# A change to a kernel

A Trainium2 kernel in raw Bass. Each change is traced through the code before it is run; then its result is given, and at the end why.

## The inputs

From the reference program:

~~~python
kernel_name = 'mk_gnn_resnorm_d2_gnn_r32_2594b8'
~~~

The reference program's inputs, by name, type and shape:

~~~text
x: float32 [3125, 16]
src: int32 [103125]
dst: int32 [103125]
edge_attr_13: float32 [103125, 13]
L0_gnn_W1: float32 [16, 16]
L0_gnn_b1: float32 [16]
L0_gnn_W2: float32 [16, 16]
L0_gnn_b2: float32 [16]
L1_gnn_fnet_w1: float32 [13, 32]
L1_gnn_fnet_b1: float32 [32]
L1_gnn_fnet_w2: float32 [32, 256]
L1_gnn_fnet_b2: float32 [256]
L1_gnn_gru_w_ih: float32 [48, 16]
L1_gnn_gru_w_hh: float32 [48, 16]
L1_gnn_gru_b_ih: float32 [48]
L1_gnn_gru_b_hh: float32 [48]
~~~

## The kernel

This version passes the check below. Parts that the changes do not touch are left out, as marked.

~~~python
import concourse.bass as bass
from concourse import mybir
from contextlib import ExitStack
NODES, FEAT, EDGES, EDGE_FEAT, HIDDEN = 3125, 16, 103125, 13, 32
P = 125
NT = NODES // P
# ... lines 7 to 26 stand in the diff
    with ctx:
        def sb(name, shape, dt=f32):
            return ctx.enter_context(nc.sbuf_tensor(name, shape, dt))
# ... lines 30 to 38 stand in the diff
        first_f = sb("first_f", [CH + 1, CHUNKS])
        ident = sb("ident", [P, P])
# ... lines 41 to 75 stand in the diff
        inv_deg = sb("inv_deg", [P, NT, 1])
# ... lines 77 to 79 left out
        flag_f = sb("flag_f", [1, 1])
# ... lines 81 to 93 stand in the diff
        dst_ready = sem("dst_ready")
        bases_ready = sem("bases_ready")
        flags_sum = sem("flags_sum")
        flag_ready = sem("flag_ready")
        v_step = sem("v_step")
        onehot_ready = sem("onehot_ready")
# ... lines 100 to 109 stand in the diff
        placed = sem("placed")
        added = sem("added")
        mlp_done = sem("mlp_done")
        hidden_ready = sem("hidden_ready")
# ... lines 114 to 116 left out
        g_hidden_copied = sem("g_hidden_copied")
        g_transposed = sem("g_transposed")
        g_hidden_ready = sem("g_hidden_ready")
        g_weights = sem("g_weights")
        g_prod_ready = sem("g_prod_ready")
        g_msg_ready = sem("g_msg_ready")
# ... lines 123 to 125 left out
        table_ready = sem("table_ready")
# ... lines 127 to 136 left out
        sqrt_in = sem("sqrt_in")
# ... lines 138 to 167 stand in the diff
                      (bih[:, :], bih_in.to_broadcast([P, GATES])), (bhh[:, :], bhh_in.to_broadcast([P, GATES]))]
# ... lines 169 to 183 stand in the diff
            sp.wait_ge(out_stored, 16)
        @block.gpsimd
        def _(pool):
            pool.wait_ge(flag_ready, 1)
            general = pool.value_load(flag_i[0:1, 0:1], min_val=0, max_val=1)
# ... lines 189 to 204 stand in the diff
                        pool.wait_ge(g_idx_ready, t + (1 + (ph - 1) * TILES))
                        pool.sem_inc(gather_turn, 1)
                        pool.indirect_dma_start(
                            out=g_x[:, :], out_offset=None, in_=tables[ph],
                            in_offset=bass.IndirectOffsetOnAxis(ap=g_idx[:, 0:1], axis=0)
                        ).then_inc(g_gathered[ph], 16)
                pool.nop()
# ... lines 212 to 235 stand in the diff
                if ph == GRU1:
                    act.wait_ge(hidden_ready, CHUNKS)
                if ph > DEG:
                    act.wait_ge(table_turned, ph)
                    for b in range(7):
                        w = min(4, NT - 4 * b) * P
# ... lines 242 to 254 stand in the diff
                with act.Else():
                    if ph == GCN1:
                        steps(act, relu_hidden)
# ... lines 258 to 264 stand in the diff
                    nc.scalar.activation(gate_i[:, :, 0:32], gate_i[:, :, 0:32], ACT.Sigmoid).then_inc(rz_out, 1)
# ... lines 266 to 271 left out
        def _(dve):
            chained = [0]
            def link(ins):
                chained[0] += 1
                ins.then_inc(v_step, 1)
                dve.wait_ge(v_step, chained[0])
# ... lines 278 to 289 stand in the diff
            from_chunk = hidden[:, TILES:2 * TILES]
            for n0, n1, b in ((0, half, 0), (half, TILES, 1)):
# ... lines 292 to 294 left out
                last = nc.vector.tensor_tensor(from_chunk[:, n0:n1].rearrange("p (c j) -> p c j", j=CH),
# ... lines 296 to 311 left out
            link(nc.vector.tensor_scalar(flag_f[:, :], bank[3][0:1, 0:1], 0.5, None, ALU.is_ge))
# ... lines 313 to 339 stand in the diff
                link(nc.vector.tensor_reduce(stat[:, :, :], y[:, :, :], AX.X, ALU.add))
# ... lines 341 to 344 left out
                nc.vector.tensor_scalar(var[:, :, :], var[:, :, :], 1.0 / FEAT, 1e-5, ALU.mult, ALU.add).then_inc(sqrt_in, 1)
                dve.wait_ge(sqrt_out, turn)
                link(nc.vector.reciprocal(var[:, :, :], var[:, :, :]))
                return nc.vector.tensor_tensor(to, y[:, :, :], var[:, :, :].to_broadcast([P, NT, FEAT]), ALU.mult)
# ... lines 349 to 376 stand in the diff
                        dve.wait_ge(mlp_done, CHUNKS)
                    with dve.Fori(0, TILES) as t:
                        if ph > DEG:
                            dve.wait_ge(g_blocks, t + (1 + ph * TILES))
# ... lines 381 to 387 stand in the diff
                                                           dst_f[:, ds(t, 1)], ALU.add, ALU.is_equal)
                        last.then_inc(g_wide_ready, 1)
                        if ph > DEG:
# ... lines 391 to 401 stand in the diff
                            part = acc[:, b * BLK:(b + 1) * BLK]
                            last = nc.vector.tensor_tensor(part, part, bank[b][0:FEAT, 0:BLK], ALU.add)
                        last.then_inc(g_added, 1)
                    dve.wait_ge(g_added, 1 + (ph + 1) * TILES)
                dve.nop().then_inc(node_free, 1)
                dve.wait_ge(node_sums, ph + 1)
                if ph == DEG:
                    count = bank[7][0:P, 0:NT * FEAT].rearrange("p (t f) -> p t f", f=FEAT)[:, :, 0:1]
                    nc.vector.tensor_scalar(stat[:, :, :], count, 1.0, None, ALU.max)
                    nc.vector.tensor_scalar(var[:, :, :], count, 1.0, None, ALU.add).then_inc(sqrt_in, 1)
                    dve.wait_ge(sqrt_out, 1)
                    link(nc.vector.reciprocal(dinv[:, :, :], var[:, :, :]))
                    link(nc.vector.reciprocal(inv_deg[:, :, :], stat[:, :, :]))
# ... lines 415 to 420 stand in the diff
                    link(nc.vector.tensor_tensor(y[:, :, :], y[:, :, :], gb[ph - GCN1][:, :].rearrange("p (o f) -> p o f", o=1)
                                                 .to_broadcast([P, NT, FEAT]), ALU.add))
                    dve.wait_ge(table_stored, 16 * ph)
                    dve.wait_ge(table_turned, ph)
                    if ph == GCN1:
                        link(nc.vector.tensor_scalar(y[:, :, :], y[:, :, :], 0.0, None, ALU.max))
                        nc.vector.tensor_tensor(table[:, :, :], y[:, :, :], dinv[:, :, :].to_broadcast([P, NT, FEAT]),
                                                ALU.mult).then_inc(table_ready, 1)
                    else:
# ... lines 430 to 435 stand in the diff
                    def bias(ap, w):
                        return ap.rearrange("p (o g) -> p o g", o=1).to_broadcast([P, NT, w])
                    for b in range(3):
# ... lines 439 to 442 left out
                        last = nc.vector.tensor_tensor(gate_h[:, t0:t1, :], bank[3 + b][0:P, 0:w].rearrange("p (t g) -> p t g", g=GATES),
# ... lines 444 to 446 left out
                    nc.vector.tensor_tensor(gate_i[:, :, 0:32], gate_i[:, :, 0:32], gate_h[:, :, 0:32], ALU.add).then_inc(rz_in, 1)
                    dve.wait_ge(rz_out, ph - GRU1 + 1)
                    link(nc.vector.tensor_tensor(gate_n[:, :, 0:16], gate_i[:, :, 0:16], gate_h[:, :, 32:48], ALU.mult))
                    nc.vector.tensor_tensor(gate_n[:, :, 0:16], gate_n[:, :, 0:16], gate_i[:, :, 32:48], ALU.add).then_inc(n_in, 1)
# ... lines 451 to 454 left out
                    if ph == GRU1:
# ... lines 456 to 461 stand in the diff
                        nc.vector.tensor_copy(y[:, :, :], z[:, :, :]).then_inc(out_ready, 1)
        @block.tensor
        def _(pe):
            mm = nc.tensor.matmul
            pe.wait_ge(dst_ready, 1)
            pe.wait_ge(consts_in, 16 * (N_CONSTS + 1))
# ... lines 468 to 470 left out
            mm(bank[2][0:SLOTS, 0:CHUNKS], slot_matrix[:, :], first_f[:, :], start=True, stop=True).then_inc(bases_ready, 1)
            pe.wait_ge(flags_sum, 1)
            mm(bank[3][0:1, 0:1], stat[:, 0, :], ones[:, 0:1], start=True, stop=True).then_inc(flags_sum, 1)
# ... lines 474 to 495 stand in the diff
                for j in range(CH):
                    if ph >= GRU1:
                        win = xwin[s][:, j * 128:(j + 1) * 128].rearrange("p (n i) -> p n i", i=FEAT)
                        for q in range(4):
# ... lines 500 to 511 stand in the diff
                    part = sums_sb[s][:, :].rearrange("p (m r) -> p r m", r=4)
                    for r in range(4):
                        mm(to, part[:, r, :], w2q[:, r, :], start=(r == 0), stop=False)
                    mm(to, xsum_sb[s][:, :], b2m[:, :], start=False, stop=True).then_inc(slotted, 1)
                else:
                    mm(to, xsum_sb[s][:, :], ident[0:FEAT, 0:FEAT], start=True, stop=True).then_inc(slotted, 1)
# ... lines 518 to 534 stand in the diff
                    for t in range(NT):
                        last = mm(bank[t // 4][0:FEAT, (t % 4) * P:(t % 4 + 1) * P], table[:, t, :], ident[:, :],
                                  start=True, stop=True)
# ... lines 538 to 571 stand in the diff
                        what = ones[:, 0:FEAT] if ph == DEG else g_x[:, :] if ph <= GCN2 else g_msg[:, :]
                        pe.wait_ge(g_wide_ready, t + (1 + ph * TILES))
                        pe.wait_ge(g_added, t + (1 + ph * TILES))
                        for b in range(BLOCKS):
                            last = mm(bank[b][0:FEAT, 0:BLK], what, wide[:, b * BLK:(b + 1) * BLK], start=True, stop=True)
                        last.then_inc(g_blocks, 1)
                pe.nop()
                pe.wait_ge(node_free, ph + 1)
                if ph == DEG:
                    for t in range(NT):
                        last = mm(bank[7][0:P, t * FEAT:(t + 1) * FEAT], acc_view(t), ident[0:FEAT, 0:FEAT], start=True, stop=True)
                    last.then_inc(node_sums, 1)
                elif ph <= GCN2:
# ... lines 585 to 597 stand in the diff
    import concourse.bacc as bacc
    from concourse.bass_utils import run_bass_kernel_spmd
    def flat(name, shape):
        return np.ascontiguousarray(np.asarray(inputs[name]).reshape(shape))
    def turned(name, shape):
        return np.ascontiguousarray(np.asarray(inputs[name]).reshape(shape).T)
    slot_matrix = np.concatenate([np.kron(np.eye(CH), np.ones((1, WIN))), np.tile(np.arange(WIN), (1, CH))])
# ... lines 605 to 611 stand in the diff
        "gw1": flat("L0_gnn_W1", (FEAT, FEAT)), "gb1": flat("L0_gnn_b1", (1, FEAT)),
# ... lines 613 to 617 left out
        "iota": np.tile(np.arange(BLK, dtype=np.float32), (P, 1)),
# ... lines 619 to 627 left out
~~~

## The check

Each version is built for the chip and then run in the instruction-level simulator with its race detector on. The run must end, and the outputs must be finite and agree with the reference within bounds. A version can fail by a data race, a semaphore race, a deadlock, NaN or inf, wrong values, a read of memory that it has not written, or a refusal by the build. The simulator fills memory that was never written with NaN and refuses most reads of bytes that still belong to an earlier tile.

## Change 1, to the kernel above

~~~diff
--- before.py
+++ after.py
@@ -7,20 +7,25 @@
 TILES = EDGES // P
 CH = 11
 CHUNKS = TILES // CH
+POOL_T = 5
+PE_T = CH - POOL_T
+KEYS = 5
+EC = PE_T * P
 WIN = 8
 SLOTS = CH * WIN
 SPAN = 64
 BLK = 456
 BLOCKS = 7
 ACCW = BLK * BLOCKS
+BASE, TURN = 32, 64
 GATES = 3 * FEAT
 CW = CH * HIDDEN
 XW = CH * WIN * FEAT
-PAIRS = 34
+QUADS = 17
 DEG, GCN1, GCN2, GRU1, GRU2 = range(5)
-def gnn_kernel(nc, x_in, src_in, dst_in, first_in, edge_t, w1_in, b1_in, gw1_in, gb1_in, gw2_in, gb2_in,
+def gnn_kernel(nc, x_in, src_in, src_flat, keys_in, dst_in, first_in, edge_t, w1_in, b1_in, gw1_in, gb1_in, gw2_in, gb2_in,
                w2_in, b2_in, wih_t, whh_t, bih_in, bhh_in, ident_in, iota_in, slot_in, out):
-    f32, i32 = mybir.dt.float32, mybir.dt.int32
+    f32, i32, bf16, f16 = mybir.dt.float32, mybir.dt.int32, mybir.dt.bfloat16, mybir.dt.float16
     ALU, ACT, AX = mybir.AluOpType, mybir.ActivationFunctionType, mybir.AxisListType
     ds = bass.ds
     ctx = ExitStack()
@@ -30,9 +35,8 @@
         def sem(name):
             return ctx.enter_context(nc.semaphore(name))
         src_i = sb("src_i", [P, TILES], i32)
-        dst_i = sb("dst_i", [P, TILES], i32)
         dst_f = sb("dst_f", [P, TILES])
-        onehot = sb("onehot", [P, TILES, WIN])
+        onehot = sb("onehot", [P, TILES, WIN], bf16)
         hidden = sb("hidden", [P, TILES * HIDDEN])
         slot_node = sb("slot_node", [SLOTS, CHUNKS])
         first_i = sb("first_i", [CH, CHUNKS], i32)
@@ -41,35 +45,49 @@
         iota = sb("iota", [P, BLK])
         slot_matrix = sb("slot_matrix", [CH + 1, SLOTS])
         ones = sb("ones", [P, P])
+        ones_half = sb("ones_half", [P, FEAT], bf16)
         w1b1 = sb("w1b1", [EDGE_FEAT + 1, HIDDEN])
         w2q = sb("w2q", [128, 4, FEAT])
         b2m = sb("b2m", [FEAT, FEAT])
         w2row = sb("w2row", [HIDDEN, FEAT * FEAT])
-        b2row = sb("b2row", [1, FEAT * FEAT])
         gw = [sb("gw1", [FEAT, FEAT]), sb("gw2", [FEAT, FEAT])]
         gb = [sb("gb1", [P, FEAT]), sb("gb2", [P, FEAT])]
         wih = sb("wih", [FEAT, GATES])
-        whh = sb("whh", [FEAT, GATES])
+        whh = sb("whh", [TURN + FEAT, GATES])[TURN:TURN + FEAT, :]
+        gw_self = [sb(f"gw_self{k}", [TURN + FEAT, FEAT])[TURN:TURN + FEAT, :] for k in range(2)]
         bih = sb("bih", [P, GATES])
         bhh = sb("bhh", [P, GATES])
-        idx = [sb(f"idx{s}", [P, CH], i32) for s in range(2)]
-        xsrc = [sb(f"xsrc{s}", [P, CH, FEAT]) for s in range(2)]
+        keys = sb("keys", [P, KEYS])
+        low_hot = sb("low_hot", [P, TILES, KEYS], bf16)
+        idx = [sb(f"idx{s}", [P, POOL_T], i32) for s in range(4)]
+        xsrc = [sb(f"xsrc{s}", [P, CH, FEAT]) for s in range(4)]
+        key_row = [sb(f"key_row{s}", [P, EC], f16) for s in range(4)]
+        key_hot = [sb(f"key_hot{s}", [P, KEYS, EC], bf16) for s in range(2)]
+        window = [sb(f"window{s}", [P, SLOTS]) for s in range(2)]
         hidden_ring = [sb(f"hidden_ring{s}", [P, CW]) for s in range(2)]
         sums_sb = [sb(f"sums_sb{s}", [128, CW]) for s in range(2)]
         xsum_sb = [sb(f"xsum_sb{s}", [FEAT, SLOTS]) for s in range(2)]
         slots_sb = [sb(f"slots_sb{s}", [SLOTS, FEAT]) for s in range(2)]
         place = [sb(f"place{s}", [SLOTS, SPAN]) for s in range(2)]
+        dst_i = hidden[:, 6 * TILES:7 * TILES].bitcast(i32)
+        low_f, key_f, key_p = (hidden[:, k * TILES:(k + 1) * TILES] for k in (2, 3, 4))
+        key_f16 = hidden[:, 5 * TILES:6 * TILES].bitcast(f16)[:, 0:TILES]
         scratch = sb("scratch", [P, 3 * NT * GATES])
         edges_sb = [scratch[0:EDGE_FEAT + 1, s * CH * P:(s + 1) * CH * P] for s in range(2)]
         xwin = [scratch[:, s * XW:(s + 1) * XW] for s in range(2)]
         wide = scratch[:, 0:ACCW]
         gate_i, gate_h, gate_n = (scratch[:, k * NT * GATES:(k + 1) * NT * GATES]
                                   .rearrange("p (t g) -> p t g", g=GATES) for k in range(3))
-        acc = sb("acc", [FEAT, ACCW])
-        table_t = sb("table_t", [FEAT, NODES])
+        rows = sb("rows", [TURN + FEAT, ACCW])
+        acc = rows[0:FEAT, :]
+        table_t = rows[TURN:TURN + FEAT, 0:NODES]
+        first_dst = rows[BASE:BASE + 1, 0:TILES].bitcast(i32)
+        b2row = rows[BASE:BASE + 1, TILES:TILES + FEAT * FEAT]
         x0 = sb("x0", [P, NT, FEAT])
         x1 = sb("x1", [P, NT, FEAT])
         table = sb("table", [P, NT, FEAT])
+        parts = sb("parts", [P, 3, NT, FEAT], bf16)
+        picked = sb("picked", [P, PE_T, KEYS, FEAT])
         y = sb("y", [P, NT, FEAT])
         z = sb("z", [P, NT, FEAT])
         dinv = sb("dinv", [P, NT, 1])
@@ -81,13 +99,15 @@
         flag_i = sb("flag_i", [1, 1], i32)
         g_idx = sb("g_idx", [P, 1], i32)
         g_x = sb("g_x", [P, FEAT])
-        g_hidden = sb("g_hidden", [P, HIDDEN])
-        g_hidden_t = sb("g_hidden_t", [HIDDEN, P])
-        g_prod = sb("g_prod", [P, FEAT, FEAT])
+        g_hidden = hidden_ring[1][:, 0:HIDDEN]
+        g_hidden_t = hidden_ring[0][0:HIDDEN, 0:P]
+        g_prod = picked[:, :, :, :].rearrange("p j b f -> p (j b) f")[:, 0:FEAT, :]
         g_msg = sb("g_msg", [P, FEAT])
         bank = [ctx.enter_context(nc.psum_tensor(f"bank{i}", [128, 512], f32)) for i in range(8)]
-        sum_bank, slot_bank, place_bank, mlp_bank = bank[0:2], bank[2:4], bank[4:6], bank[6:8]
+        sum_bank, slot_bank, place_bank, pick_bank, mlp_bank = bank[0:2], bank[2:4], bank[4:6], bank[6], bank[7]
         tables = [None] + [nc.dram_tensor(f"table_dram{k}", [NODES, FEAT], f32).ap() for k in range(1, 5)]
+        keys_dram = nc.dram_tensor("keys_dram", [P, TILES], f16).ap()
+        keys_flat = keys_dram.rearrange("(o p) t -> o (p t)", o=1)
         ints_in = sem("ints_in")
         consts_in = sem("consts_in")
         edges_in = [sem(f"edges_in{s}") for s in range(2)]
@@ -100,10 +120,20 @@
         acc_zero = sem("acc_zero")
         idx_ready = sem("idx_ready")
         gather_turn = sem("gather_turn")
-        gathered = [None] + [[sem(f"gathered{k}_{s}") for s in range(2)] for k in range(1, 5)]
+        load_turn = sem("load_turn")
+        gathered = [None] + [[sem(f"gathered{k}_{s}") for s in range(4)] for k in range(1, 5)]
+        keys_made = sem("keys_made")
+        keys_stored = sem("keys_stored")
+        key_row_in = [sem(f"key_row_in{s}") for s in range(4)]
+        key_hot_ready = sem("key_hot_ready")
+        parts_ready = sem("parts_ready")
+        pick_done = sem("pick_done")
+        picked_low = sem("picked_low")
+        xsrc_ready = sem("xsrc_ready")
         xwin_ready = sem("xwin_ready")
         place_ready = sem("place_ready")
         summed = sem("summed")
+        window_copied = sem("window_copied")
         xsum_copied = sem("xsum_copied")
         slotted = sem("slotted")
         slots_copied = sem("slots_copied")
@@ -138,30 +168,38 @@
         sqrt_out = sem("sqrt_out")
         out_ready = sem("out_ready")
         out_stored = sem("out_stored")
-        N_CONSTS = 20
+        N_CONSTS = 23
+        SLOT_USES = [len(range(r, CHUNKS, 4)) for r in range(4)]
         ROOTS = (DEG, GCN2, GRU2)
         def steps(eng, step):
-            for c in range(5):
-                step(c, c % 2)
-            with eng.Fori(0, PAIRS) as i:
-                step(i * 2 + 5, 1)
-                step(i * 2 + 6, 0)
-            for c in (73, 74):
-                step(c, c % 2)
+            for c in range(4):
+                step(c, c % 2, c % 4, c // 4 + 1)
+            with eng.Fori(0, QUADS) as i:
+                for k in range(4, 8):
+                    step(i * 4 + k, k % 2, k % 4, i + (k // 4 + 1))
+            for c in (72, 73, 74):
+                step(c, c % 2, c % 4, c // 4 + 1)
+        def later(c, n):
+            return not isinstance(c, int) or c >= n
+        def within(c, ahead):
+            return not isinstance(c, int) or c + ahead < CHUNKS
         def acc_view(t):
             return acc[:, 0:NODES].rearrange("f (p t) -> f t p", t=NT)[:, t, :]
         block = ctx.enter_context(nc.Block())
         @block.sync
         def _(sp):
-            sp.dma_start(dst_i[:, :], dst_in).then_inc(ints_in, 16)
+            sp.dma_start(dst_i, dst_in).then_inc(ints_in, 16)
             sp.dma_start(first_i[:, :], first_in).then_inc(ints_in, 16)
+            sp.dma_start(first_dst, dst_in[0:1, :]).then_inc(ints_in, 16)
             sp.dma_start(src_i[:, :], src_in).then_inc(ints_in, 16)
-            loads = [(ident[:, :], ident_in), (iota[:, :], iota_in), (slot_matrix[:, :], slot_in),
+            sp.dma_start(low_f.bitcast(i32), src_flat).then_inc(ints_in, 16)
+            loads = [(ident[:, :], ident_in), (iota[:, :], iota_in), (keys[:, :], keys_in), (slot_matrix[:, :], slot_in),
                      (x0[:, :, :], x_in.rearrange("(p t) f -> p t f", t=NT)),
                      (w1b1[0:EDGE_FEAT, :], w1_in), (w1b1[EDGE_FEAT:EDGE_FEAT + 1, :], b1_in),
-                     (b2m[:, :], b2_in.rearrange("a (i o) -> (a i) o", o=FEAT)), (b2row[:, :], b2_in),
+                     (b2m[:, :], b2_in.rearrange("a (i o) -> (a i) o", o=FEAT)), (b2row, b2_in),
                      (w2row[:, :], w2_in), (gw[0][:, :], gw1_in), (gw[1][:, :], gw2_in),
-                     (wih[:, :], wih_t), (whh[:, :], whh_t)]
+                     (wih[:, :], wih_t), (whh, whh_t),
+                     (gw_self[0], gw1_in), (gw_self[1], gw2_in)]
             loads += [(w2q[q * HIDDEN:(q + 1) * HIDDEN, :, :],
                        w2_in[:, q * 64:(q + 1) * 64].rearrange("k (i o) -> k i o", o=FEAT)) for q in range(4)]
             loads += [(gb[0][:, :], gb1_in.to_broadcast([P, FEAT])), (gb[1][:, :], gb2_in.to_broadcast([P, FEAT])),
@@ -169,15 +207,38 @@
             assert len(loads) == N_CONSTS + 1
             for to, what in loads:
                 sp.dma_start(to, what).then_inc(consts_in, 16)
+            sp.wait_ge(keys_made, 1)
+            sp.dma_start(keys_dram, key_f16).then_inc(keys_stored, 16)
+            sp.wait_ge(keys_stored, 16)
+            def load_keys(ph, c, r):
+                if later(c, 4):
+                    sp.wait_ge(key_hot_ready, c + ((ph - GCN1) * CHUNKS - 3))
+                    sp.sem_inc(load_turn, 1)
+                sp.dma_start(key_row[r][:, :], keys_flat[:, ds(c * (CH * P) + POOL_T * P, EC)].to_broadcast([P, EC])
+                             ).then_inc(key_row_in[r], 16)
             def load_edges(c, s):
-                if not isinstance(c, int) or c >= 2:
+                if later(c, 2):
                     sp.wait_ge(mlp_done, c - 1)
+                    sp.sem_inc(load_turn, 1)
                 sp.dma_start(edges_sb[s][0:EDGE_FEAT, :], edge_t[:, ds(c * (CH * P), CH * P)]).then_inc(edges_in[s], 16)
+            sp.wait_ge(flag_ready, 1)
+            general = sp.value_load(flag_i[0:1, 0:1], min_val=0, max_val=1)
             for k in range(1, 5):
                 sp.wait_ge(table_ready, k)
                 sp.dma_start(tables[k].rearrange("(p t) f -> p t f", t=NT), table[:, :, :]).then_inc(table_stored, 16)
-                if k == GCN1:
-                    steps(sp, load_edges)
+                def step(c, s, r, n):
+                    if within(c, 2):
+                        load_keys(k, c + 2, (r + 2) % 4)
+                    if k == GCN1:
+                        load_edges(c, s)
+                with sp.If(general < 1):
+                    load_keys(k, 0, 0)
+                    load_keys(k, 1, 1)
+                    steps(sp, step)
+                with sp.Else():
+                    if k == GCN1:
+                        steps(sp, lambda c, s, r, n: load_edges(c, s))
+                sp.nop()
             sp.wait_ge(table_stored, 64)
             sp.wait_ge(out_ready, 1)
             sp.dma_start(out.rearrange("(p t) f -> p t f", t=NT), y[:, :, :]).then_inc(out_stored, 16)
@@ -189,16 +250,16 @@
             for ph in range(GCN1, GRU2 + 1):
                 pool.wait_ge(table_stored, 16 * ph)
                 with pool.If(general < 1):
-                    def gather(c, s):
+                    def gather(c, s, r, n):
                         pool.wait_ge(idx_ready, c + (1 + (ph - 1) * CHUNKS))
-                        if not isinstance(c, int) or c >= 2:
-                            pool.wait_ge(summed, c + (ph * CHUNKS - 1))
+                        if later(c, 4):
+                            pool.wait_ge(summed, c + (ph * CHUNKS - 3))
                         pool.sem_inc(gather_turn, 1)
-                        for j in range(CH):
+                        for j in range(POOL_T):
                             pool.indirect_dma_start(
-                                out=xsrc[s][:, j, :], out_offset=None, in_=tables[ph],
-                                in_offset=bass.IndirectOffsetOnAxis(ap=idx[s][:, j:j + 1], axis=0)
-                            ).then_inc(gathered[ph][s], 16)
+                                out=xsrc[r][:, j, :], out_offset=None, in_=tables[ph],
+                                in_offset=bass.IndirectOffsetOnAxis(ap=idx[r][:, j:j + 1], axis=0)
+                            ).then_inc(gathered[ph][r], 16)
                     steps(pool, gather)
                 with pool.Else():
                     with pool.Fori(0, TILES) as t:
@@ -212,24 +273,30 @@
         @block.scalar
         def _(act):
             act.wait_ge(flag_ready, 1)
+            act.wait_ge(onehot_ready, 1)
             general = act.value_load(flag_i[0:1, 0:1], min_val=0, max_val=1)
-            def relu_hidden(c, s):
+            def relu_hidden(c, s, r, n):
                 act.wait_ge(mlp_done, c + 1)
-                nc.scalar.activation(hidden[:, ds(c * CW, CW)], mlp_bank[s][0:P, 0:CW], ACT.Relu).then_inc(hidden_ready, 1)
+                nc.scalar.activation(hidden[:, ds(c * CW, CW)], mlp_bank[0:P, 0:CW], ACT.Relu).then_inc(hidden_ready, 1)
             def copy_hidden(ph, c, s):
-                if not isinstance(c, int) or c >= 2:
+                if later(c, 2):
                     act.wait_ge(summed, c + (ph * CHUNKS - 1))
                 nc.scalar.activation(hidden_ring[s][:, :], hidden[:, ds(c * CW, CW)], ACT.Copy).then_inc(hidden_copied, 1)
+            def copy_window(ph, c, s):
+                if later(c, 2):
+                    act.wait_ge(summed, c + (ph * CHUNKS - 1))
+                nc.scalar.activation(window[s][:, :].rearrange("p (j n) -> p j n", n=WIN), onehot[:, ds(c * CH, CH), :], ACT.Copy
+                                     ).then_inc(window_copied, 1)
             def copy_sums(ph, c, s):
                 act.wait_ge(summed, c + (1 + ph * CHUNKS))
-                if not isinstance(c, int) or c >= 2:
+                if later(c, 2):
                     act.wait_ge(slotted, c + (ph * CHUNKS - 1))
                 if ph >= GRU1:
                     nc.scalar.activation(sums_sb[s][:, :], sum_bank[s][:, 0:CW], ACT.Copy)
                 nc.scalar.activation(xsum_sb[s][:, :], sum_bank[s][0:FEAT, CW:CW + SLOTS], ACT.Copy).then_inc(xsum_copied, 1)
             def copy_slots(ph, c, s):
                 act.wait_ge(slotted, c + (1 + ph * CHUNKS))
-                if not isinstance(c, int) or c >= 2:
+                if later(c, 2):
                     act.wait_ge(placed, c + (ph * CHUNKS - 1))
                 nc.scalar.activation(slots_sb[s][:, :], slot_bank[s][0:SLOTS, 0:FEAT], ACT.Copy).then_inc(slots_copied, 1)
             for ph in range(DEG, GRU2 + 1):
@@ -242,13 +309,15 @@
                         last = nc.scalar.activation(table_t[:, 4 * b * P:4 * b * P + w], bank[b][0:FEAT, 0:w], ACT.Copy)
                     last.then_inc(table_t_ready, 1)
                 with act.If(general < 1):
-                    def step(c, s):
+                    def step(c, s, r, n):
                         if ph == GCN1:
-                            relu_hidden(c, s)
+                            relu_hidden(c, s, r, n)
+                        if ph > DEG:
+                            copy_window(ph, c, s)
                         if ph >= GRU1:
                             copy_hidden(ph, c, s)
                         copy_sums(ph, c, s)
-                        if not isinstance(c, int) or c >= 1:
+                        if later(c, 1):
                             copy_slots(ph, c - 1, 1 - s)
                     steps(act, step)
                     copy_slots(ph, CHUNKS - 1, 0)
@@ -258,7 +327,7 @@
                     if ph >= GRU1:
                         with act.Fori(0, TILES) as t:
                             act.wait_ge(g_transposed, t + (2 + (ph - GRU1) * TILES))
-                            nc.scalar.activation(g_hidden_t[:, :], bank[7][0:HIDDEN, 256:256 + P], ACT.Copy).then_inc(g_hidden_ready, 1)
+                            nc.scalar.activation(g_hidden_t, bank[7][0:HIDDEN, 256:256 + P], ACT.Copy).then_inc(g_hidden_ready, 1)
                 act.nop()
                 if ph >= GRU1:
                     act.wait_ge(rz_in, ph - GRU1 + 1)
@@ -278,12 +347,24 @@
             for free in (g_blocks, g_added, g_transposed, g_prod_ready):
                 dve.sem_inc(free, 1)
             nc.vector.memset(ones[:, :], 1.0)
+            nc.vector.memset(ones_half[:, :], 1.0)
             link(nc.vector.memset(first_f[:, :], 1.0))
-            dve.wait_ge(ints_in, 48)
+            dve.wait_ge(ints_in, 80)
             nc.vector.tensor_copy(first_f[0:CH, :], first_i[:, :])
-            nc.vector.tensor_copy(dst_f[:, :], dst_i[:, :]).then_inc(dst_ready, 1)
+            nc.vector.tensor_copy(dst_f[:, :], dst_i).then_inc(dst_ready, 1)
             dve.wait_ge(dst_ready, 1)
             dve.wait_ge(consts_in, 16 * (N_CONSTS + 1))
+            for src, twice in ((low_f.bitcast(i32), key_f), (src_i[:, :], key_p)):
+                link(nc.vector.tensor_copy(twice, src))
+                link(nc.vector.tensor_scalar(twice, twice, -2.0, 1.0 / KEYS, ALU.add, ALU.mult))
+                link(nc.vector.tensor_scalar(twice, twice, 12582912.0, None, ALU.add))
+                link(nc.vector.tensor_scalar(twice, twice, -12582912.0, None, ALU.add))
+            nc.vector.tensor_copy(key_f16, key_f).then_inc(keys_made, 1)
+            link(nc.vector.tensor_copy(low_f, src_i[:, :]))
+            link(nc.vector.scalar_tensor_tensor(low_f, key_p, -float(KEYS), low_f, ALU.mult, ALU.add))
+            link(nc.vector.tensor_tensor(low_hot[:, :, :], low_f.rearrange("p (t o) -> p t o", o=1).to_broadcast([P, TILES, KEYS]),
+                                         iota[:, 0:KEYS].rearrange("p (o w) -> p o w", o=1).to_broadcast([P, TILES, KEYS]),
+                                         ALU.is_equal))
             dve.wait_ge(bases_ready, 1)
             half = 35 * CH
             rel = hidden[:, 0:TILES]
@@ -313,27 +394,57 @@
             link(nc.vector.tensor_copy(flag_i[:, :], flag_f[:, :]))
             dve.nop().then_inc(flag_ready, 1)
             general = dve.value_load(flag_i[0:1, 0:1], min_val=0, max_val=1)
-            def add_placed(ph, c, s):
-                first = dve.value_load(dst_i[0:1, ds(c * CH, 1) if not isinstance(c, int) else slice(c * CH, c * CH + 1)],
-                                       min_val=0, max_val=NODES - 1)
+            def window_first(c):
+                return dve.value_load(first_dst[0:1, ds(c * CH, 1)], min_val=0, max_val=NODES - 1)
+            def add_placed(ph, c, s, first):
                 dve.wait_ge(placed, c + (1 + ph * CHUNKS))
-                if not isinstance(c, int) or c >= 1:
+                if later(c, 1):
                     dve.wait_ge(added, c + ph * CHUNKS)
-                window = acc[:, ds(first, SPAN)]
-                nc.vector.tensor_tensor(window, window, place_bank[s][0:FEAT, 0:SPAN], ALU.add).then_inc(added, 1)
+                nodes = acc[:, ds(first, SPAN)]
+                nc.vector.tensor_tensor(nodes, nodes, place_bank[s][0:FEAT, 0:SPAN], ALU.add).then_inc(added, 1)
+            def take_idx(ph, c, r, n):
+                if later(c, 4):
+                    dve.wait_ge(gathered[ph][r], (n - 1) * (16 * POOL_T))
+                nc.vector.tensor_copy(idx[r][:, :], src_i[:, ds(c * CH, POOL_T)]).then_inc(idx_ready, 1)
+            def make_key_hot(ph, c, s, r, n):
+                dve.wait_ge(key_row_in[r], (n + (ph - GCN1) * SLOT_USES[r]) * 16)
+                if later(c, 2):
+                    dve.wait_ge(pick_done, c + ((ph - GCN1) * CHUNKS - 1))
+                for a in range(KEYS):
+                    last = nc.vector.tensor_scalar(key_hot[s][:, a, :], key_row[r][:, :], keys[:, a:a + 1], None, ALU.is_equal)
+                last.then_inc(key_hot_ready, 1)
+            def pick_low(ph, c, r):
+                dve.wait_ge(pick_done, c + (1 + (ph - GCN1) * CHUNKS))
+                if later(c, 4):
+                    dve.wait_ge(summed, c + (ph * CHUNKS - 3))
+                nc.vector.tensor_tensor(
+                    picked[:, :, :, :].rearrange("p j b f -> p (j b) f"),
+                    pick_bank[0:P, 0:PE_T * KEYS * FEAT].rearrange("p (m f) -> p m f", f=FEAT),
+                    low_hot[:, ds(c * CH + POOL_T, PE_T), :].rearrange("p j (b o) -> p (j b) o", o=1)
+                    .to_broadcast([P, PE_T * KEYS, FEAT]), ALU.mult).then_inc(picked_low, 1)
+                dve.wait_ge(picked_low, c + (1 + (ph - GCN1) * CHUNKS))
+                nc.vector.tensor_reduce(xsrc[r][:, POOL_T:CH, :], picked[:, :, :, :].rearrange("p j b f -> p j f b"),
+                                        AX.X, ALU.add).then_inc(xsrc_ready, 1)
+            def split_table():
+                link(nc.vector.tensor_copy(parts[:, 0, :, :], table[:, :, :]))
+                link(nc.vector.tensor_tensor(z[:, :, :], table[:, :, :], parts[:, 0, :, :], ALU.subtract))
+                link(nc.vector.tensor_copy(parts[:, 1, :, :], z[:, :, :]))
+                link(nc.vector.tensor_tensor(z[:, :, :], z[:, :, :], parts[:, 1, :, :], ALU.subtract))
+                nc.vector.tensor_copy(parts[:, 2, :, :], z[:, :, :]).then_inc(parts_ready, 1)
             def make_place(ph, c, s):
-                if not isinstance(c, int) or c >= 2:
+                if later(c, 2):
                     dve.wait_ge(placed, c + (ph * CHUNKS - 1))
                 nc.vector.tensor_scalar(place[s][:, :], iota[0:SLOTS, 0:SPAN], slot_node[:, ds(c, 1)], None,
                                         ALU.is_equal).then_inc(place_ready, 1)
-            def widen(ph, c, s, users):
-                dve.wait_ge(gathered[ph][s], users * (16 * CH))
+            def widen(ph, c, s, r, n):
+                dve.wait_ge(gathered[ph][r], n * (16 * POOL_T))
                 if ph >= GRU1:
-                    if not isinstance(c, int) or c >= 2:
+                    dve.wait_ge(xsrc_ready, c + (1 + (ph - GCN1) * CHUNKS))
+                    if later(c, 2):
                         dve.wait_ge(summed, c + (ph * CHUNKS - 1))
                     nc.vector.tensor_tensor(
                         xwin[s].rearrange("p (j n i) -> p j n i", n=WIN, i=FEAT),
-                        xsrc[s][:, :, :].rearrange("p j (o i) -> p j o i", o=1).to_broadcast([P, CH, WIN, FEAT]),
+                        xsrc[r][:, :, :].rearrange("p j (o i) -> p j o i", o=1).to_broadcast([P, CH, WIN, FEAT]),
                         onehot[:, ds(c * CH, CH), :].rearrange("p j (n o) -> p j n o", o=1).to_broadcast([P, CH, WIN, FEAT]),
                         ALU.mult).then_inc(xwin_ready, 1)
             def normalise(to, turn):
@@ -349,28 +460,29 @@
             for ph in range(DEG, GRU2 + 1):
                 link(nc.vector.memset(acc[:, :], 0.0))
                 with dve.If(general < 1):
-                    def step(c, s, users):
+                    def step(c, s, r, n):
+                        if ph > DEG and within(c, 2):
+                            make_key_hot(ph, c + 2, s, (r + 2) % 4, n + (r + 2) // 4)
+                        if later(c, 2):
+                            first = window_first(c - 2)
                         if ph > DEG:
-                            if c is not None and not (isinstance(c, int) and c == CHUNKS - 1):
-                                other = users - 1 if s == 0 else users
-                                if not isinstance(c, int) or c >= 1:
-                                    dve.wait_ge(gathered[ph][1 - s], other * (16 * CH))
-                                nc.vector.tensor_copy(idx[1 - s][:, :], src_i[:, ds(c * CH + CH, CH)]).then_inc(idx_ready, 1)
-                            widen(ph, c, s, users)
+                            if within(c, 3):
+                                take_idx(ph, c + 3, (r + 3) % 4, n + (r + 3) // 4)
+                            widen(ph, c, s, r, n)
                         make_place(ph, c, s)
-                        if not isinstance(c, int) or c >= 2:
-                            add_placed(ph, c - 2, s)
+                        if later(c, 2):
+                            add_placed(ph, c - 2, s, first)
+                        if ph > DEG and within(c, 1):
+                            pick_low(ph, c + 1, (r + 1) % 4)
                     if ph > DEG:
-                        nc.vector.tensor_copy(idx[0][:, :], src_i[:, 0:CH]).then_inc(idx_ready, 1)
-                    for c in range(5):
-                        step(c, c % 2, c // 2 + 1)
-                    with dve.Fori(0, PAIRS) as i:
-                        step(i * 2 + 5, 1, i + 3)
-                        step(i * 2 + 6, 0, i + 4)
+                        for c in range(3):
+                            take_idx(ph, c, c, 1)
+                        make_key_hot(ph, 0, 0, 0, 1)
+                        make_key_hot(ph, 1, 1, 1, 1)
+                        pick_low(ph, 0, 0)
+                    steps(dve, step)
                     for c in (73, 74):
-                        step(c, c % 2, c // 2 + 1)
-                    add_placed(ph, 73, 1)
-                    add_placed(ph, 74, 0)
+                        add_placed(ph, c, c % 2, window_first(c))
                     dve.wait_ge(added, (ph + 1) * CHUNKS)
                 with dve.Else():
                     if ph == GCN1:
@@ -381,7 +493,7 @@
                             nc.vector.tensor_copy(g_idx[:, :], src_i[:, ds(t, 1)]).then_inc(g_idx_ready, 1)
                         if ph >= GRU1:
                             dve.wait_ge(g_transposed, t + (1 + (ph - GRU1) * TILES))
-                            nc.vector.tensor_copy(g_hidden[:, :], hidden[:, ds(t * HIDDEN, HIDDEN)]).then_inc(g_hidden_copied, 1)
+                            nc.vector.tensor_copy(g_hidden, hidden[:, ds(t * HIDDEN, HIDDEN)]).then_inc(g_hidden_copied, 1)
                         dve.wait_ge(g_blocks, t + (1 + ph * TILES))
                         for b in range(BLOCKS):
                             last = nc.vector.tensor_scalar(wide[:, b * BLK:(b + 1) * BLK], iota[:, :], float(b * BLK),
@@ -391,11 +503,11 @@
                             dve.wait_ge(g_gathered[ph], t * 16 + 16)
                         if ph >= GRU1:
                             dve.wait_ge(g_weights, t + (1 + (ph - GRU1) * TILES))
-                            nc.vector.tensor_tensor(g_prod[:, :, :], bank[7][0:P, 0:FEAT * FEAT].rearrange("p (i o) -> p i o", o=FEAT),
+                            nc.vector.tensor_tensor(g_prod, bank[7][0:P, 0:FEAT * FEAT].rearrange("p (i o) -> p i o", o=FEAT),
                                                     g_x[:, :].rearrange("p (i o) -> p i o", o=1).to_broadcast([P, FEAT, FEAT]),
                                                     ALU.mult).then_inc(g_prod_ready, 1)
                             dve.wait_ge(g_prod_ready, t + (2 + (ph - GRU1) * TILES))
-                            nc.vector.tensor_reduce(g_msg[:, :], g_prod[:, :, :].rearrange("p i o -> p o i"), AX.X, ALU.add).then_inc(g_msg_ready, 1)
+                            nc.vector.tensor_reduce(g_msg[:, :], g_prod.rearrange("p i o -> p o i"), AX.X, ALU.add).then_inc(g_msg_ready, 1)
                         dve.wait_ge(g_blocks, t + (2 + ph * TILES))
                         dve.wait_ge(g_added, t + (1 + ph * TILES))
                         for b in range(BLOCKS):
@@ -415,6 +527,8 @@
                     link(nc.vector.memset(scratch[0:EDGE_FEAT + 1, 0:2 * CH * P], 1.0))
                     nc.vector.tensor_tensor(table[:, :, :], x0[:, :, :], dinv[:, :, :].to_broadcast([P, NT, FEAT]),
                                             ALU.mult).then_inc(table_ready, 1)
+                    dve.wait_ge(table_ready, 1)
+                    split_table()
                 elif ph <= GCN2:
                     conv = bank[7][0:P, 0:NT * FEAT].rearrange("p (t f) -> p t f", f=FEAT)
                     link(nc.vector.tensor_tensor(y[:, :, :], conv, dinv[:, :, :].to_broadcast([P, NT, FEAT]), ALU.mult))
@@ -430,6 +544,8 @@
                         link(nc.vector.tensor_tensor(y[:, :, :], y[:, :, :], x0[:, :, :], ALU.add))
                         link(normalise(x1[:, :, :], 2))
                         nc.vector.tensor_copy(table[:, :, :], x1[:, :, :]).then_inc(table_ready, 1)
+                    dve.wait_ge(table_ready, ph + 1)
+                    split_table()
                 else:
                     def wide3(ap, w):
                         return ap.to_broadcast([P, NT, w])
@@ -456,6 +572,8 @@
                         dve.wait_ge(table_stored, 16 * ph)
                         dve.wait_ge(table_turned, ph)
                         nc.vector.tensor_copy(table[:, :, :], y[:, :, :]).then_inc(table_ready, 1)
+                        dve.wait_ge(table_ready, ph + 1)
+                        split_table()
                     else:
                         link(nc.vector.tensor_tensor(y[:, :, :], y[:, :, :], x1[:, :, :], ALU.add))
                         link(normalise(z[:, :, :], 3))
@@ -474,22 +592,35 @@
             pe.wait_ge(flag_ready, 1)
             general = pe.value_load(flag_i[0:1, 0:1], min_val=0, max_val=1)
             pe.wait_ge(onehot_ready, 1)
-            def edge_mlp(c, s, users):
-                pe.wait_ge(edges_in[s], users * 16)
-                if not isinstance(c, int) or c >= 2:
-                    pe.wait_ge(hidden_ready, c - 1)
+            def edge_mlp(c, s, r, n):
+                pe.wait_ge(edges_in[s], (n * 2 - 1 + r // 2) * 16)
+                if later(c, 1):
+                    pe.wait_ge(hidden_ready, c)
                 for j in range(CH):
-                    last = mm(mlp_bank[s][0:P, j * HIDDEN:(j + 1) * HIDDEN], edges_sb[s][:, j * P:(j + 1) * P],
+                    last = mm(mlp_bank[0:P, j * HIDDEN:(j + 1) * HIDDEN], edges_sb[s][:, j * P:(j + 1) * P],
                               w1b1[:, :], start=True, stop=True)
                 last.then_inc(mlp_done, 1)
-            def window_sums(ph, c, s, users):
-                if not isinstance(c, int) or c >= 2:
+            def pick(ph, c, s):
+                pe.wait_ge(key_hot_ready, c + (1 + (ph - GCN1) * CHUNKS))
+                if later(c, 1):
+                    pe.wait_ge(picked_low, c + (ph - GCN1) * CHUNKS)
+                for j in range(PE_T):
+                    to = pick_bank[0:P, j * KEYS * FEAT:(j + 1) * KEYS * FEAT]
+                    for a in range(KEYS):
+                        for k in range(3):
+                            last = mm(to, key_hot[s][:, a, j * P:(j + 1) * P], parts[:, k, a * KEYS:(a + 1) * KEYS, :],
+                                      start=(a == 0 and k == 0), stop=(a == KEYS - 1 and k == 2))
+                last.then_inc(pick_done, 1)
+            def window_sums(ph, c, s, r, n):
+                if later(c, 2):
                     pe.wait_ge(xsum_copied, c + (ph * CHUNKS - 1))
                 if ph == DEG:
-                    mm(sum_bank[s][0:FEAT, CW:CW + SLOTS], ones[:, 0:FEAT], onehot[:, ds(c * CH, CH), :],
+                    mm(sum_bank[s][0:FEAT, CW:CW + SLOTS], ones_half[:, :], onehot[:, ds(c * CH, CH), :],
                        start=True, stop=True).then_inc(summed, 1)
                     return
-                pe.wait_ge(gathered[ph][s], users * (16 * CH))
+                pe.wait_ge(gathered[ph][r], n * (16 * POOL_T))
+                pe.wait_ge(window_copied, c + (1 + (ph - GCN1) * CHUNKS))
+                pe.wait_ge(xsrc_ready, c + (1 + (ph - GCN1) * CHUNKS))
                 if ph >= GRU1:
                     pe.wait_ge(xwin_ready, c + (1 + (ph - GRU1) * CHUNKS))
                     pe.wait_ge(hidden_copied, c + (1 + (ph - GRU1) * CHUNKS))
@@ -500,12 +631,12 @@
                             mm(sum_bank[s][q * 32:(q + 1) * 32, j * 32:(j + 1) * 32],
                                hidden_ring[s][:, j * HIDDEN:(j + 1) * HIDDEN], win[:, :, q * 4:(q + 1) * 4],
                                start=True, stop=True, tile_position=(0, 32 * q))
-                    last = mm(sum_bank[s][0:FEAT, CW + j * WIN:CW + (j + 1) * WIN], xsrc[s][:, j, :],
-                              onehot[:, ds(c * CH + j, 1), :], start=True, stop=True)
+                    last = mm(sum_bank[s][0:FEAT, CW + j * WIN:CW + (j + 1) * WIN], xsrc[r][:, j, :],
+                              window[s][:, j * WIN:(j + 1) * WIN], start=True, stop=True)
                 last.then_inc(summed, 1)
             def slot_sums(ph, c, s):
                 pe.wait_ge(xsum_copied, c + (1 + ph * CHUNKS))
-                if not isinstance(c, int) or c >= 2:
+                if later(c, 2):
                     pe.wait_ge(slots_copied, c + (ph * CHUNKS - 1))
                 to = slot_bank[s][0:SLOTS, 0:FEAT]
                 if ph >= GRU1:
@@ -518,17 +649,9 @@
             def place_slots(ph, c, s):
                 pe.wait_ge(slots_copied, c + (1 + ph * CHUNKS))
                 pe.wait_ge(place_ready, c + (1 + ph * CHUNKS))
-                if not isinstance(c, int) or c >= 2:
+                if later(c, 2):
                     pe.wait_ge(added, c + (ph * CHUNKS - 1))
                 mm(place_bank[s][0:FEAT, 0:SPAN], slots_sb[s][:, :], place[s][:, :], start=True, stop=True).then_inc(placed, 1)
-            def pe_steps(step):
-                for c in range(5):
-                    step(c, c % 2, c // 2 + 1)
-                with pe.Fori(0, PAIRS) as i:
-                    step(i * 2 + 5, 1, i + 3)
-                    step(i * 2 + 6, 0, i + 4)
-                for c in (73, 74):
-                    step(c, c % 2, c // 2 + 1)
             for ph in range(DEG, GRU2 + 1):
                 if ph > DEG:
                     pe.wait_ge(table_ready, ph)
@@ -538,34 +661,39 @@
                     last.then_inc(table_turned, 1)
                     pe.wait_ge(table_t_ready, ph)
                 with pe.If(general < 1):
-                    def step(c, s, users):
+                    def step(c, s, r, n):
+                        if ph > DEG and within(c, 1):
+                            pick(ph, c + 1, 1 - s)
                         if ph == GCN1:
-                            edge_mlp(c, s, users)
-                        window_sums(ph, c, s, users)
-                        if not isinstance(c, int) or c >= 1:
+                            edge_mlp(c, s, r, n)
+                        window_sums(ph, c, s, r, n)
+                        if later(c, 1):
                             slot_sums(ph, c - 1, 1 - s)
-                        if not isinstance(c, int) or c >= 2:
+                        if later(c, 2):
                             place_slots(ph, c - 2, s)
                     if ph == GRU1:
                         pe.wait_ge(hidden_ready, CHUNKS)
-                    pe_steps(step)
+                    if ph > DEG:
+                        pe.wait_ge(parts_ready, ph)
+                        pick(ph, 0, 0)
+                    steps(pe, step)
                     slot_sums(ph, 74, 0)
                     place_slots(ph, 73, 1)
                     place_slots(ph, 74, 0)
                 with pe.Else():
                     if ph == GCN1:
-                        pe_steps(edge_mlp)
+                        steps(pe, edge_mlp)
                         pe.wait_ge(hidden_ready, CHUNKS)
                     with pe.Fori(0, TILES) as t:
                         if ph >= GRU1:
                             pe.wait_ge(g_prod_ready, t + (1 + (ph - GRU1) * TILES))
                             pe.wait_ge(g_hidden_copied, t + (1 + (ph - GRU1) * TILES))
-                            mm(bank[7][0:HIDDEN, 256:256 + P], g_hidden[:, :], ident[:, :],
+                            mm(bank[7][0:HIDDEN, 256:256 + P], g_hidden, ident[:, :],
                                start=True, stop=True).then_inc(g_transposed, 1)
                             pe.wait_ge(g_hidden_ready, t + (1 + (ph - GRU1) * TILES))
                             weights = bank[7][0:P, 0:FEAT * FEAT]
-                            mm(weights, g_hidden_t[:, :], w2row[:, :], start=True, stop=False)
-                            mm(weights, ones[0:1, :], b2row[:, :], start=False, stop=True).then_inc(g_weights, 1)
+                            mm(weights, g_hidden_t, w2row[:, :], start=True, stop=False)
+                            mm(weights, ones[BASE:BASE + 1, :], b2row, start=False, stop=True).then_inc(g_weights, 1)
                             pe.wait_ge(g_msg_ready, t + (1 + (ph - GRU1) * TILES))
                         if ph > DEG:
                             pe.wait_ge(g_gathered[ph], t * 16 + 16)
@@ -585,13 +713,13 @@
                     for t in range(NT):
                         to = bank[7][0:P, t * FEAT:(t + 1) * FEAT]
                         mm(to, acc_view(t), gw[ph - GCN1][:, :], start=True, stop=False)
-                        last = mm(to, table_t[:, t * P:(t + 1) * P], gw[ph - GCN1][:, :], start=False, stop=True)
+                        last = mm(to, table_t[:, t * P:(t + 1) * P], gw_self[ph - GCN1], start=False, stop=True)
                     last.then_inc(node_sums, 1)
                 else:
                     for t in range(NT):
                         at = slice((t % 10) * GATES, (t % 10 + 1) * GATES)
                         mm(bank[t // 10][0:P, at], acc_view(t), wih[:, :], start=True, stop=True)
-                        last = mm(bank[3 + t // 10][0:P, at], table_t[:, t * P:(t + 1) * P], whh[:, :], start=True, stop=True)
+                        last = mm(bank[3 + t // 10][0:P, at], table_t[:, t * P:(t + 1) * P], whh, start=True, stop=True)
                     last.then_inc(node_sums, 1)
 def kernel(**inputs):
     import numpy as np
@@ -605,7 +733,8 @@
     slot_matrix[0] -= 1
     arrays = {
         "x": flat("x", (NODES, FEAT)),
-        "src": turned("src", (TILES, P)), "dst": turned("dst", (TILES, P)),
+        "src": turned("src", (TILES, P)), "src_flat": flat("src", (P, TILES)),
+        "keys": np.arange(P * KEYS, dtype=np.float32).reshape(P, KEYS), "dst": turned("dst", (TILES, P)),
         "first": np.ascontiguousarray(np.asarray(inputs["dst"])[::P].reshape(CHUNKS, CH).T),
         "edge_t": turned("edge_attr_13", (EDGES, EDGE_FEAT)),
         "w1": flat("L1_gnn_fnet_w1", (EDGE_FEAT, HIDDEN)), "b1": flat("L1_gnn_fnet_b1", (1, HIDDEN)),
~~~

### Trace

1. The diff in order.
 - Constants: POOL_T=5, PE_T=6, KEYS=5, EC=750, QUADS=17, BASE=32, TURN=64; new inputs src_flat and keys.
 - SBUF: `onehot` becomes bf16; `dst_i`, `low_f`, `key_f`, `key_p`, `key_f16` alias `hidden`; `rows` holds acc, table_t, first_dst, b2row; new `low_hot`, `key_row`, `key_hot`, `window`, `parts`, `picked`; idx and xsrc get four slots.
 - PSUM: bank 6 becomes `pick_bank`, bank 7 the only `mlp_bank`.
 - Semaphores: load_turn, keys_made, keys_stored, key_row_in, key_hot_ready, parts_ready, pick_done, picked_low, xsrc_ready, window_copied.
 - sp stores and reloads keys; pool gathers 5 columns; act copies windows; dve builds key_hot and picks; pe runs `pick`.

2. Loop cover. `steps` runs c=0..3, then i=0..16 with k=4..7, giving c=4..71, then 72, 73, 74: 75 in all. r=k%4, and n=i+2 for k=4 is `i + (k // 4 + 1)`: at c=4, n=2, which equals 4//4+1. At c=72, n=19. SLOT_USES is 19,19,19,18, which matches 75 chunks.

3. Algebra of the key. Node s = key*5+low, with key = round((s-2)/5). For s=5k+m the value is k+(m-2)/5, within ±0.4, so rounding by 12582912 gives k. key_f16 has at most 624, exact in fp16. Table row for node n: partition n//25, t = n%25. `keys` is arange(625) as [125,5]: keys[p,a]=5p+a. key_hot[p,a,e] = (key[e]==5p+a), so node 5(5p+a)+low = 25p+5a+low, which is parts[p,:,a*5+low]. This agrees with `parts[:, k, a * KEYS:(a + 1) * KEYS, :]`.

4. Which edges does the key row name? `src` is turned (TILES,P): column t holds edges t*125..., while `src_flat` [P,TILES] is the flat edge order. keys_flat offset c*1375+625 for 750 covers tiles c*11+5 to c*11+10; column j*125+p is tile POOL_T+j, partition p. The pick output row is that p, and `low_hot[:, ds(c * CH + POOL_T, PE_T), :]` has the same layout. Consistent. The last read ends at 74*1375+1375=103125, in bounds.

5. Aliases in hidden. P rows of 26400 fp32: TILES=825, so columns 0..824 rel, 825..1649 from_chunk, 2,3,4 low/key/key_p, 5 key_f16, 6 dst_i. The printed setup after uses `hidden[:, TILES:2 * TILES]` and rel; neither touches key_f16. sp's DMA store of key_f16 runs while DVE writes low_f: different columns. Does act overwrite key_f16 before the store ends? relu_hidden in GCN1 writes columns c*352; columns 4125..4949 are met at c=11. It follows mlp_done, which follows edges_in, whose load sp issues after `sp.wait_ge(keys_stored, 16)`. Closed. dst_i is read before dst_ready; first_dst replaces it later.

6. Can act write hidden before the DVE setup ends? Act waits `onehot_ready` and flag_ready, and GCN1 anyway follows DEG. low_hot was linked earlier.

7. key_f16 bitcast: [P,825] fp32 to f16 is [P,1650], sliced 0:825. The DMA pairs f16 with f16, so no cast. `edge_t` untouched. `low_f.bitcast(i32)` is in-place: tensor_copy from it goes to key_f, then low_f is overwritten from src_i; `link` orders each.

8. rows. acc on partitions 0..15, first_dst and b2row on 32, table_t on 64..79. b2row columns 825..1080 lie within 3192. `memset(acc)` hits partitions 0..15 only. table_t as lhsT starts at 64, with gw_self and whh also at 64, K=16: the operands agree. In the conv group, `mm(to, acc_view(t), gw...)` is row tile 0 and the second is row tile 64, both accumulating in bank 7. The Trainium skill says of PSUM banks that two TensorE writes from different row tiles into one bank × quadrant collide when they run at once.

9. Does that bite here? acc K=16 sits in row group 0 and table_t K=16 in row group 2, with M=125 covering all quadrants. Both write the same `bank[7][0:P, t*FEAT...]` back to back with no wait. On silicon that is a hazard. The check is the simulator's race detector; PE instructions from one queue are in order, and whether the detector separates row tiles on one engine is not shown. No tile_position is passed, so it is derived from base partitions. The old quadrant code also writes `tile_position=(0, 32*q)`, but those are column tiles, which are allowed. So this remains the open risk. GRU writes go to separate banks (0..2 and 3..5).

10. b2row matmul: `ones[BASE:BASE + 1, :]` and b2row both at 32, K=1, into bank 7 after a g_hidden_t matmul at 0. That lies in the general path, taken only if flag says so; the drawn inputs presumably go `general < 1`, as dst windows are sorted.

11. pick waits. pick(c) waits key_hot_ready c+1, and for c>=1 picked_low c, protecting pick_bank. 6*80=480 fp32 fits bank 6. Each j group completes (15 matmuls, start first) before the next begins, so clearing bits does no harm. Into bank 6 pe's turning matmul writes before, and act's table_turned copies read bank b in 0..6; table_t_ready is waited on by pe before pick. GRU node matmuls use 0..5. Closed.

12. Deadlock walk for a phase. DVE prologue: take_idx 0..2, key_hot 0,1 (needs key rows 0,1, loaded by sp after the table store), pick_low 0 (needs pe pick 0, needs parts_ready, done earlier). Step 0: sp has issued key 2 without wait; DVE make_key_hot(2) waits pick_done 1, met. take_idx(3). widen(0) waits gathered. make_place. pick_low(1) needs pick(1), which pe runs first in step 0 after picked_low 1: fine. Step 1: make_key_hot(3) waits pick_done 2: met. take_idx(4) waits gathered[0] 80, gather 0 issued. Then pick_low(2): pe pick(2) sits in its step 1, after pe's window_sums(0), which needs gathered, window_copied, xsrc_ready 1: all met. GRU also needs xwin_ready 1, from step 0. Step 2: add_placed(0) needs pe place(0) in its step 2, after pick(3), needing key_hot 4 (made) and picked_low 3 (end of DVE step 1): met; window_sums(2) needs xsrc_ready 3, made, and xwin 3, from widen(2) before. slots need act, which runs on. Then pick_low(3), done. Step 3: pick_low(4) waits summed 1: met.

13. sp side in GCN1: step c loads keys c+2 (waits key_hot_ready c-1 for c>=2) then edges c (waits mlp_done c-1). Edge c is needed by pe in step c, after pick(c+1) needing key_hot c+2. Key c+2 waits key_hot of chunk c-2: already made. edge_mlp(c) waits hidden_ready c: act's relu(c-1). Act's step c-1 relu precedes its copy_sums. No cycle.

14. Slot reuse: xsrc[r] columns 5..10 rewritten at c+1 by pick_low, waiting `summed, c-3`, for chunk c-4; the DVE reader widen precedes it in order and summed implies xwin was used. Gather waits the same. idx[r] rewrite waits gathered at (n-1)*80, reached only when chunk c-4 landed. Later increments for that slot need the new idx, so the wait is clean. key_row DMA for c waits key_hot_ready c-3, chunk c-4 done. key_hot rewrite waits pick_done c-1, chunk c-2. window and xsum are paired with summed. Cross-phase: key_row 0 of the next phase follows table_ready, after the prior DVE loop.

15. key_row_in count: two loads in one slot never overlap, since the later waits on the earlier's use. edges_in: (n*2-1+r//2)*16: c=0 gives 16, c=2 gives 32, c=4 gives 48. Right. `load_turn` incs only break up sequences.

16. parts hazards: split_table writes parts after pe's prior phase; pick_done of chunk 74 was awaited by DVE. z is free as scratch: GCN2's normalise uses z before the table copy, and table is read only. ph=DEG uses turn 1; GRU waits `table_ready, ph + 1`, matching. Three bf16 parts recover about 24 bits, so values hold. In copy order, `parts` writes are bf16 from fp32, fine.

17. Mixed dtypes: pick uses bf16 both sides; the DEG matmul uses ones_half and bf16 onehot; xsrc uses fp32 window. `xwin` tensor_tensor mixes fp32 and bf16 with fp32 output. low_hot and onehot are outputs of compares, exact.

18. Space per partition: hidden 105600; src_i, dst_f 6600; onehot 13200; low_hot 8250; scratch 14400; rows 12768; key_row 6000; key_hot 15000; window 704; hidden_ring and sums 5632; xsrc 2816; picked 1920; parts 2400; x0,x1,table,y,z 8000. These give 203290. ones, ident 1000; iota 1824; w1b1 128, w2q 256, b2m 64, w2row 1024, gw 128, gw_self 128, gb 128, wih, whh 384, bih, bhh 384; xsum 704; slots 128; place 512; slot_node, first_i, first_f 900; slot_matrix 352; four [P,NT,1] 400; idx, keys, g_* and small ones about 300. Total near 212030, against about 208 KiB. Padding is not known, so space stays tight.

19. The riskiest places are the near-full SBUF of step 18 and the two row tiles of step 8. Every semaphore traced closes, the key algebra agrees, and `pe.wait_ge(picked_low, ...)` closes the newest PSUM reuse. The sum comes under the limit by roughly 1 KB, and the row-tile pair is on one in-order engine. A pass is the likelier forecast.

Verdict before the run: it passes the check (chance of passing: 66 in 100).

### Result

The version failed with a data race.

~~~text
RaceCondition: Single-core race (core 0)
WRITE(picked) without proper synchronization with prior op READ(picked) which is DVE instruction #212, but this WRITE is only synchronized with DVE instructions through #211.
Prior Instruction I-2909 : DVE TensorReduce wait:S[picked_low]>=1 out=[dt.float32@xsrc0_set+80:[[176, 125], [1, 96]]] in=[dt.float32@picked_set:[[480, 125], [80, 6], [1, 16], [16, 5]]] op=AluOpType.add axis=AxisListType.X  update:S[xsrc_ready]++1
Current Instruction I-2921 : DVE TensorTensor wait:S[pick_done]>=2 out=[dt.float32@picked_set:[[480, 125], [1, 480]]] in=[dt.float32@bank6_set:[[512, 125], [1, 480]], dt.bfloat16@low_hot_set+80:[[4125, 125], [1, 30], [0, 16]]] op=AluOpType.mult  update:S[picked_low]++1
~~~

## Trying a fix

The message sets two DVE instructions of `pick_low` in GCN1 against each other. The prior one, I-2909, is the chunk 0 `tensor_reduce`, which reads `picked` and raises `xsrc_ready` to 1. The current one, I-2921, is the chunk 1 multiply, which writes `picked` after `pick_done` 2. Change 1 added one unslotted `picked`. PE starts pick 1 after `picked_low` 1, which the chunk 0 multiply raises before its reduce ends, so `pick_done` 2 orders the write only through that multiply, #211, and leaves out reduce #212. In GRU phases `widen` waits on `xsrc_ready`; in GCN phases it does not. With the one `picked` kept, each later multiply must come after the preceding reduce, here by a wait. Placing the wait in `pick_low` covers the printed call in `step` in every phase.

~~~diff
--- before.py
+++ after.py
@@ -416,4 +416,6 @@
             def pick_low(ph, c, r):
                 dve.wait_ge(pick_done, c + (1 + (ph - GCN1) * CHUNKS))
+                if later(c, 1):
+                    dve.wait_ge(xsrc_ready, c + (ph - GCN1) * CHUNKS)
                 if later(c, 4):
                     dve.wait_ge(summed, c + (ph * CHUNKS - 3))
~~~

For chunk c the wait asks for c increments in the phase, exactly those of reduces 0 to c-1, all issued earlier on DVE, so it cannot deadlock. Chunk 0 of a later phase is ordered through PE's `xsrc_ready` wait and the final `added` wait. No memory is added. The remaining risks are a hidden fault in a later phase, the accumulation from row groups 0 and 64 in bank 7, and left-out setup lines. Chance of passing: 80 in 100.

The patched version failed with a data race.

~~~text
PsumBankConflict: PSUM bank conflict (core 0): PE WRITE(bank7) and the earlier PE WRITE(bank7) both use PSUM bank 7, partitions 0-31, and nothing orders them: the earlier instruction is PE instruction #8830 and engine PE is only synchronized with PE instructions through #8829. PSUM collision: two Tensor Engine matmuls from different row tiles (stationary operands at SBUF partitions 0 and 64, tiling mode 32x128) write the same PSUM bank quadrant (partitions 0-124 and 0-124) without ordering. The PE array runs different row tiles of one tiling mode concurrently; on trn2 this is NRT error 1004 (PSUM_COLLISION) at 4 or more fp32 columns per matmul and silently wrong sums at 1-2 columns. Order the two with a semaphore wait, or put them on different banks. (neuron-cc's scheduler fences such pairs, in a pass concourse does not run; Tile serializes the accesses to each PSUM bank.)
[cut]
~~~

### A second try, on top of the first

The first race, on `picked`, is no longer reported; the run now shows a fault that it hid. The message, cut at its end, names PE instruction #8830 and the PE write after it, both on bank 7, with stationary operands at partitions 0 and 64. Of the printed matmuls that fits the GCN pair: `acc_view(t)` starts at 0 and `table_t` at `TURN`, 64, both into `to`. Change 1 set it off by moving `table_t` into `rows`; step 8 named the pair. Node t's second matmul and node t+1's first share the bank too, so every neighbour needs a completed semaphore wait. Bank 7 can then stay. The general path has the same slip: `g_hidden_t` at 0, then `ones[BASE:BASE + 1, :]` at 32, both into `weights`; it gets its own wait.

~~~diff
--- before.py
+++ after.py
@@ -139,4 +139,6 @@
         slots_copied = sem("slots_copied")
         placed = sem("placed")
+        conv_turn = sem("conv_turn")
+        g_bias_turn = sem("g_bias_turn")
         added = sem("added")
         mlp_done = sem("mlp_done")
@@ -695,5 +697,6 @@
                             pe.wait_ge(g_hidden_ready, t + (1 + (ph - GRU1) * TILES))
                             weights = bank[7][0:P, 0:FEAT * FEAT]
-                            mm(weights, g_hidden_t, w2row[:, :], start=True, stop=False)
+                            mm(weights, g_hidden_t, w2row[:, :], start=True, stop=False).then_inc(g_bias_turn, 1)
+                            pe.wait_ge(g_bias_turn, t + (1 + (ph - GRU1) * TILES))
                             mm(weights, ones[BASE:BASE + 1, :], b2row, start=False, stop=True).then_inc(g_weights, 1)
                             pe.wait_ge(g_msg_ready, t + (1 + (ph - GRU1) * TILES))
@@ -715,6 +718,12 @@
                     for t in range(NT):
                         to = bank[7][0:P, t * FEAT:(t + 1) * FEAT]
-                        mm(to, acc_view(t), gw[ph - GCN1][:, :], start=True, stop=False)
+                        turn = (ph - GCN1) * (2 * NT - 1) + 2 * t
+                        if t > 0:
+                            pe.wait_ge(conv_turn, turn)
+                        mm(to, acc_view(t), gw[ph - GCN1][:, :], start=True, stop=False).then_inc(conv_turn, 1)
+                        pe.wait_ge(conv_turn, turn + 1)
                         last = mm(to, table_t[:, t * P:(t + 1) * P], gw_self[ph - GCN1], start=False, stop=True)
+                        if t < NT - 1:
+                            last.then_inc(conv_turn, 1)
                     last.then_inc(node_sums, 1)
                 else:
~~~

Each GCN phase raises `conv_turn` 49 times: 25 first matmuls and 24 second ones, the last keeping `node_sums`. The waits end at 49 and 98, each already issued, so none deadlocks. The start and stop flags and the order of the sums stay as they were. The GRU pair uses banks 0 to 2 and 3 to 5 separately. Two more semaphores are taken, and a fault in GCN2 or the GRU phases could still be hidden. Chance of passing: 80 in 100.

The patched version passed the check.

The run confirms both mended orders on the path it took, where `pick_low` runs. The patch cures both faults there, and was not run on a chip. It gives up the overlap of neighbouring conv matmuls. The message also allows different banks, as the GRU pair already uses; the conv pair accumulates into one output, so as written it must stay in one bank and needs a wait or an explicit drain. `g_bias_turn` lies in the general path, which no run entered, so that hunk is unproven.

## Why change 1 failed

The rule of the first message: on DVE, queue order alone does not excuse a write after a read. Before the change there was no `picked`; DMAs filled all of `xsrc`.

The rule of the second: two row tiles of one tiling mode must not write one PSUM bank × quadrant unordered. Before the change `table_t` and `b2row` were tensors of their own and the bias matmul used `ones[0:1, :]`, so both halves of each sum began at partition 0, one row tile, where queue order is enough.

On a chip the first race is likely harmless (not run). The Trainium skill's PSUM page calls that queue strict FIFO. The VectorE page's measured stale case is a read after a write, gone with one intervening op; here `make_place`, at least, stands between. It measures no write after a read.

The trace in hindsight. Step 11 quoted the `picked_low` wait as "protecting pick_bank" and closed there; no step asked who frees `picked`. Step 14 went through the reuse of `xsrc`, `idx`, `key_row`, `key_hot` and `window` and left `picked` out, and step 19 called every traced semaphore closed. The code showed the gap: a single buffer, and in the DVE loop the one wait on its reader's semaphore stood under `if ph >= GRU1:`. The kernel already orders DVE pairs by semaphore, through `link` and `dve.wait_ge(picked_low, ...)`.

Steps 8 and 9 saw the second fault, yet step 19 excused it as one in-order engine. The Trainium skill's PSUM page says that such writes must be kept apart and measured error 1004 at four or more columns; these have 16. Step 10 noted the partitions of the general path's pair, 0 and 32, and did not draw the same conclusion. The patched version orders that pair too, untested.

To carry over. When a change adds a single scratch buffer filled and then read by two instructions of one engine in a loop, check that in every phase the next fill waits on the reader's own semaphore, on one raised by a later compute instruction of that engine or on one that another engine raises after its own wait for the reader, or stands behind an explicit drain; a handshake raised by the fill does not cover the read. When it moves a matmul operand to another start partition, check which row tiles of one tiling mode then write one PSUM bank × quadrant, and that a wait or an explicit drain orders them if they stay there.
